# Feed-forward gate and up projections split into two signalled halves, with the second max-score pass moved between them on PE

A Trainium2 kernel in raw Bass, reviewed for correctness before it was run.

## The reference

~~~python
import numpy as np
import jax
import jax.numpy as jnp
def _softmax(x, axis=-1):
    return jax.nn.softmax(x, axis=axis)
def _gelu(x):
    return jax.nn.gelu(x, approximate=True)
def _silu(x):
    return jax.nn.silu(x)
def _sigmoid(x):
    return jax.nn.sigmoid(x)
def _layernorm(x, axis=-1, eps=1e-05):
    m = jnp.mean(x, axis=axis, keepdims=True)
    v = jnp.var(x, axis=axis, keepdims=True)
    return (x - m) / jnp.sqrt(v + eps)
def _scatter_add(tgt, idx, src, axis=0):
    return tgt.at[idx].add(src)
def _segment_sum(src, seg, n):
    return jax.ops.segment_sum(src, seg, n)
kernel_name = 'mk_seq_postln_d1_jaxref_r8_ff2d49'
def setup_inputs(seed: int=0):
    np.random.seed(seed)
    _w = jnp.asarray
    def _L0_attn_setup():
        import jax, jax.numpy as jnp
        import numpy as np
        B, S, D = (2, 256, 256)
        H, G = (16, 4)
        HD = D // H
        KV = HD * G
        key = jax.random.key(seed)
        ks = jax.random.split(key, 5)
        scale = 1.0 / np.sqrt(D)
        return {'x': jax.random.normal(ks[0], (B, S, D), dtype=jnp.float32), 'Wqkv': jax.random.normal(ks[1], (D, D + 2 * KV), dtype=jnp.float32) * scale, 'bqkv': jax.random.normal(ks[2], (D + 2 * KV,), dtype=jnp.float32) * 0.01, 'Wout': jax.random.normal(ks[3], (D, D), dtype=jnp.float32) * scale, 'bout': jax.random.normal(ks[4], (D,), dtype=jnp.float32) * 0.01}
    _L0_attn_in = _L0_attn_setup()
    def _L0_ffn_setup():
        import jax, jax.numpy as jnp
        import numpy as np
        GROUP_SIZE = 64
        def ternary_quant(w_fp32, g=GROUP_SIZE):
            w = w_fp32.astype(jnp.bfloat16)
            w_g = w.reshape(-1, g)
            scale = jnp.clip(jnp.mean(jnp.abs(w_g), axis=-1, keepdims=True), 1e-08, None)
            q = jnp.clip(jnp.round(w_g / scale), -1, 1)
            w_hat = (q * scale).reshape(w.shape)
            return w + jax.lax.stop_gradient(w_hat - w)
        def rms_norm(x):
            eps = jnp.finfo(x.dtype).eps.astype(jnp.float32)
            xf = x.astype(jnp.float32)
            inv = jax.lax.rsqrt(jnp.mean(xf * xf, axis=-1, keepdims=True) + eps)
            return (xf * inv).astype(x.dtype)
        key = jax.random.key(seed)
        k1, k2, k3 = jax.random.split(key, 3)
        B, S, D = (2, 256, 256)
        H = 4 * D
        x = jax.random.normal(k1, (B, S, D), dtype=jnp.float32).astype(jnp.bfloat16)
        w_gate_up = jax.random.normal(k2, (2 * H, D), dtype=jnp.float32) * 0.02
        w_proj = jax.random.normal(k3, (D, H), dtype=jnp.float32) * 0.02
        return {'x': x, 'w_gate_up': w_gate_up, 'w_proj': w_proj}
    _L0_ffn_in = _L0_ffn_setup()
    _d = {'L0_attn_x': _L0_attn_in['x'], 'L0_attn_Wqkv': _L0_attn_in['Wqkv'], 'L0_attn_bqkv': _L0_attn_in['bqkv'], 'L0_attn_Wout': _L0_attn_in['Wout'], 'L0_attn_bout': _L0_attn_in['bout'], 'L0_ffn_w_gate_up': _L0_ffn_in['w_gate_up'], 'L0_ffn_w_proj': _L0_ffn_in['w_proj']}
    _x0 = _d['L0_attn_x']
    _d['L0_attn_x'] = jax.random.normal(jax.random.fold_in(jax.random.key(seed), 1), (16, 256, 256), dtype=_x0.dtype)
    del _x0
    return _d
def reference(L0_attn_x, L0_attn_Wqkv, L0_attn_bqkv, L0_attn_Wout, L0_attn_bout, L0_ffn_w_gate_up, L0_ffn_w_proj):
    def _L0_attn_ref(x, Wqkv, bqkv, Wout, bout):
        import jax, jax.numpy as jnp
        import numpy as np
        B, S, D = (2, 256, 256)
        H, G = (16, 4)
        HD = D // H
        KV = HD * G
        b, s, _ = x.shape
        qkv = x @ Wqkv + bqkv
        q, k, v = jnp.split(qkv, [D, D + KV], axis=-1)
        q = q.reshape(b, s, H, HD)
        k = jnp.tile(k.reshape(b, s, G, HD), (1, 1, H // G, 1))
        v = jnp.tile(v.reshape(b, s, G, HD), (1, 1, H // G, 1))
        scores = jnp.einsum('bqhd,bkhd->bhqk', q, k) / HD
        prob = jax.nn.softmax(scores, axis=-1)
        out = jnp.einsum('bhqk,bkhd->bqhd', prob, v).reshape(b, s, D)
        return out @ Wout + bout
    def _L0_ffn_ref(x, w_gate_up, w_proj):
        import jax, jax.numpy as jnp
        import numpy as np
        GROUP_SIZE = 64
        def ternary_quant(w_fp32, g=GROUP_SIZE):
            w = w_fp32.astype(jnp.bfloat16)
            w_g = w.reshape(-1, g)
            scale = jnp.clip(jnp.mean(jnp.abs(w_g), axis=-1, keepdims=True), 1e-08, None)
            q = jnp.clip(jnp.round(w_g / scale), -1, 1)
            w_hat = (q * scale).reshape(w.shape)
            return w + jax.lax.stop_gradient(w_hat - w)
        def rms_norm(x):
            eps = jnp.finfo(x.dtype).eps.astype(jnp.float32)
            xf = x.astype(jnp.float32)
            inv = jax.lax.rsqrt(jnp.mean(xf * xf, axis=-1, keepdims=True) + eps)
            return (xf * inv).astype(x.dtype)
        wq_gu = ternary_quant(w_gate_up)
        gu = jnp.einsum('bsd,hd->bsh', x, wq_gu)
        gate, up = jnp.split(gu, 2, axis=-1)
        h = jax.nn.silu(gate) * up
        hn = rms_norm(h)
        wq_p = ternary_quant(w_proj)
        return jnp.einsum('bsh,dh->bsd', hn, wq_p)
    x = L0_attn_x
    x = _layernorm(x + _L0_attn_ref(x, L0_attn_Wqkv, L0_attn_bqkv, L0_attn_Wout, L0_attn_bout), axis=-1)
    x = _layernorm(x + _L0_ffn_ref(x, L0_ffn_w_gate_up, L0_ffn_w_proj), axis=-1)
    return x
_drawn_inputs = setup_inputs
def setup_inputs(seed=0):
    import zlib
    import numpy as np
    out = dict(_drawn_inputs(seed))
    spreads = {}
    factors = {'L0_attn_bqkv': 5.485, 'L0_attn_bout': 5.462}
    for name, (base, spread) in spreads.items():
        noise = np.random.default_rng([zlib.crc32(name.encode()), seed]).standard_normal(out[name].shape)
        drawn = base * np.exp(spread * noise) if base else spread * noise
        out[name] = jnp.asarray(drawn.astype(out[name].dtype))
    for name, factor in factors.items():
        out[name] = (out[name] * factor).astype(out[name].dtype)
    return out
~~~

## The kernel before

This version passed the check below.

Parts that the change does not touch are left out, as marked.

~~~python
from contextlib import ExitStack
import concourse.bass as bass
from concourse import mybir
ALU = mybir.AluOpType
ACT = mybir.ActivationFunctionType
AX = mybir.AxisListType
F32 = mybir.dt.float32
F32R = mybir.dt.float32r
BF16 = mybir.dt.bfloat16
P = 128
B, S, D = 16, 256, 256
H, G, HD = 16, 4, 16
KV = G * HD
F = 4 * D
TT = S // P
DT = D // P
FT = F // P
Q_GROUP = 64
LN_EPS = 1e-5
RMS_EPS = 2.0 ** -23
SLOTS = 8
LOAD_X, X_T, PROJ_Q, PROJ_K, SAVE_QK, STACK_QK, MAX0, PROJ_V = 0, 1, 2, 2, 3, 4, 6, 8
SHIFT_T = (11, 15)
EXP0 = 13
PV0 = EXP0 + 1
PV_COPY = (PV0 + 3, PV0 + 7)
PV_T = (20, 22)
LOAD_RES, ADD_BOUT, ATT_T, PROJ_O, LN1_APPLY, X1_T = 23, 24, 24, 25, 26, 27
FFN0 = 28
DOWN0 = FFN0 + 1
SUM_SQ, LN2_STATS, LN2_APPLY = 37, 38, 39
Y_COPY = DOWN0 + 7
STORE = 39
READ_W0, TURN_W0, WO_SPLIT = 1, 2, 14
LAST = SLOTS * B + STORE
LOOP_FROM, BODY = 48, 2 * SLOTS
LOOPS = (SLOTS * B - LOOP_FROM) // BODY
# ... lines 38 to 41 left out
class Step:
    def __init__(self, b, s, it):
        self.b, self.s, self.it = b, s, it
        self.par = b % 2
    def count(self, per, extra):
        v = per * self.b + extra
        assert self.it is None or v > 0
        return v if self.it is None else self.it * (2 * per) + v
    def count2(self, per, extra):
        v = per * (self.b // 2) + extra
        assert self.it is None or v > 0
        return v if self.it is None else self.it * per + v
    def seq(self):
        return self.b if self.it is None else self.it * 2 + self.b
class Slot:
    def __init__(self, t, it=None):
        self.t, self.it = t, it
    def once(self, offset):
        if (self.t - offset) % SLOTS:
            return None
        return self.chunk(offset)
    def chunk(self, offset):
        b, s = divmod(self.t - offset, SLOTS)
        if self.it is None and not 0 <= b < B:
            return None
        return Step(b, s, self.it)
def wait(eng, sem, value):
    if isinstance(value, int):
        if value > 0:
            eng.wait_ge(sem, value)
    else:
        eng.wait_ge(sem, value)
def run_slots(eng, slot):
    for t in range(LOOP_FROM):
        slot(Slot(t))
    with eng.Fori(0, LOOPS) as it:
        for t in range(BODY):
            slot(Slot(LOOP_FROM + t, it))
    for t in range(LOOP_FROM + BODY * LOOPS, LAST):
        slot(Slot(t))
def previous_use(slot, position, uses):
    for back in range(slot.t + 1):
        earlier = Slot(slot.t - back, slot.it)
        for use in sorted(uses, key=lambda u: -u[1]):
            st = earlier.once(use[0])
            if st and (back or use[1] < position):
                return st, use
    return None
def postln_layer(nc, x, Wqkv, bqkv, Wout, bout, w_gate_up, w_proj, out):
    ctx = ExitStack()
    with ctx:
        def sb(name, shape, dt=F32):
            return ctx.enter_context(nc.sbuf_tensor(name, shape, dt))
        def ps(name, shape, dt=F32):
            return ctx.enter_context(nc.psum_tensor(name, shape, dt))
        def sem(name):
            return ctx.enter_context(nc.semaphore(name))
        NGU = 2 * F // P
        wgu_raw = sb("wgu_raw", [P, NGU, D])
        wp_raw = sb("wp_raw", [P, DT, F])
        PW = 2 * D
        PG = PW // Q_GROUP
# ... lines 104 to 109 left out
        w_half = sb("w_half", [P, PG], BF16)
        wguT = sb("wguT", [P, DT, 2 * F], F32R)
        wpT = sb("wpT", [P, FT, D], F32R)
        wqkv = sb("wqkv", [P, DT, D + 2 * KV])
# ... lines 114 to 133 left out
        q_dram = nc.dram_tensor("q_dram", [2, 2, D, S], F32)
        k_dram = nc.dram_tensor("k_dram", [2, 2, KV, S], F32)
        SROWS = 4 * HD
        XROWS = SROWS + 2
# ... lines 138 to 154 left out
        x1 = sb("x1", [P, 2, TT, D])
        x1T = [sb(f"x1T_{n}", [P, 2, DT, S], F32R) for n in ("hi", "lo")]
        tanh = sb("tanh", [P, 2, S])
        gated = sb("gated", [P, 2, S])
# ... lines 159 to 172 left out
        exp_ps = ps("exp_ps", [P, TT, 2 * S])
        ffn_ps = ps("ffn_ps", [P, 2, S])
        down_ps = ps("down_ps", [P, TT, D])
        pv_ps = ps("pv_ps", [P, 2, S])
        misc_ps = [ps(f"misc{i}_ps", [P, 512]) for i in range(2)]
        w_loaded = [sem(f"w_loaded{i}") for i in range(3)]
        consts_made, k_ones = sem("consts_made"), sem("k_ones")
        w_act, w_red, w_dve, w_tr, w_ev = sem("w_act"), sem("w_red"), sem("w_dve"), sem("w_tr"), sem("w_ev")
        w_pool = sem("w_pool")
        wo_loaded, wo_hi, wo_split = sem("wo_loaded"), sem("wo_hi"), sem("wo_split")
        w_split_hi, w_split = sem("w_split_hi"), sem("w_split")
        x_loaded = [sem(f"x_loaded{i}") for i in range(2)]
        res_loaded = [sem(f"res_loaded{i}") for i in range(2)]
        xT_made, xT_hi, xT_lo = sem("xT_made"), sem("xT_hi"), sem("xT_lo")
        q_made, q_copied, q_lo = sem("q_made"), sem("q_copied"), sem("q_lo")
        k_made, k_copied, k_lo = sem("k_made"), sem("k_copied"), sem("k_lo")
        v_made, v_biased, v_copied = sem("v_made"), sem("v_biased"), sem("v_copied")
        qk_saved = [sem(f"qk_saved{i}") for i in range(2)]
        qk_stacked = [sem(f"qk_stacked{i}") for i in range(2)]
        max_scored, max_taken = sem("max_scored"), sem("max_taken")
        shift_turned, shift_split = sem("shift_turned"), sem("shift_split")
        shift_hi = sem("shift_hi")
        shift_loaded = [sem(f"shift_loaded{i}") for i in range(2)]
        exp_scored, exp_done = sem("exp_scored"), sem("exp_done")
        pv_done, pv_copied, pv_turned = sem("pv_done"), sem("pv_copied"), sem("pv_turned")
        den_done, att_done = sem("den_done"), sem("att_done")
        att_turned, attT_hi, attT_lo = sem("att_turned"), sem("attT_hi"), sem("attT_lo")
        bout_added, o_made = sem("bout_added"), sem("o_made")
        r1_done, bn1_done, var1_done, ve1_done, rstd1_done, x1_done = (
            sem("r1_done"), sem("bn1_done"), sem("var1_done"), sem("ve1_done"), sem("rstd1_done"), sem("x1_done"))
        x1_turned, x1T_hi, x1T_lo = sem("x1_turned"), sem("x1T_hi"), sem("x1T_lo")
        ffn_made, tanh_done, gated_done, h_done = sem("ffn_made"), sem("tanh_done"), sem("gated_done"), sem("h_done")
        h_hi, h_squared, h_lo, h_summed = sem("h_hi"), sem("h_squared"), sem("h_lo"), sem("h_summed")
        down_done, y_copied, sq_summed, ms_done, inv_done = (
            sem("down_done"), sem("y_copied"), sem("sq_summed"), sem("ms_done"), sem("inv_done"))
        r2_done, bn2_done, var2_done, ve2_done, rstd2_done, y_done = (
            sem("r2_done"), sem("bn2_done"), sem("var2_done"), sem("ve2_done"), sem("rstd2_done"), sem("y_done"))
        waited, sp_waited = sem("waited"), sem("sp_waited")
        stored = [sem(f"stored{i}") for i in range(2)]
        pieces = []
        for r in range(0, NGU, 2):
            pieces.append((wgu_raw[:, r:r + 2, :], 1, [a * D + k * P for k in range(DT) for a in range(2)],
                           wguT[:, :, r * P:(r + 2) * P]))
        for k in range(0, FT, 2):
            pieces.append((wp_raw[:, :, k * P:(k + 2) * P], 2, [r * 2 * P + a * P for a in range(2) for r in range(DT)],
                           wpT[:, k:k + 2, :]))
        turn_banks = (ffn_ps, down_ps)
        def piece(n, first):
            return n.t - first if n.it is None and 0 <= n.t - first < len(pieces) else None
        block = ctx.enter_context(nc.Block())
        @block.sync
        def _(sp):
            sp.dma_start(xn[:, 0], x[0].rearrange("(t p) d -> p t d", p=P)).then_inc(x_loaded[0], 16)
            sp.dma_start(wqkv[:], Wqkv.rearrange("(t p) n -> p t n", p=P)).then_inc(w_loaded[0], 16)
            with nc.allow_non_contiguous_dma("bias columns"):
                sp.dma_start(bq[:], bqkv[0:D].rearrange("(t p) -> p t", p=P)).then_inc(w_loaded[0], 16)
                sp.dma_start(bk[:], bqkv[D:D + KV].rearrange("(p o) -> p o", o=1)).then_inc(w_loaded[0], 16)
# ... lines 230 to 236 left out
            def slot(n):
                if n.it is None and n.t == STACK_QK + 1:
                    for g in range(G):
                        for i in range(2):
# ... lines 241 to 259 left out
                if st := n.once(STACK_QK):
                    sp_wait(qk_saved[st.par], st.count2(32, 32))
                    sp_wait(exp_scored, st.count(8, -8))
                    for c in range(4):
# ... lines 264 to 269 left out
                        ).then_inc(qk_stacked[st.par], 16)
                if (st := n.once(LOAD_X)) and not (st.it is None and st.b == 0):
                    sp_wait(xT_made, st.count(1, -1))
                    sp.dma_start(xn[:, st.par], x[st.seq()].rearrange("(t p) d -> p t d", p=P)
# ... lines 274 to 286 left out
        def _(pe):
            def products(dst, lhs, rhs, start=True, stop=True):
                pairs = list(zip(lhs, rhs))
                for i, (a, b) in enumerate(pairs):
                    last = pe.matmul(dst, a, b, start=start and i == 0, stop=stop and i == len(pairs) - 1)
                return last
            pe.wait_ge(consts_made, 3)
            def turn_weights(c):
                pe.wait_ge(w_pool, 2 * (c + 1))
                if c >= 2:
                    pe.wait_ge(w_ev, c - 1)
                flat = w_hat[:, c % 2].rearrange("p g e -> p (g e)")
                for i, at in enumerate(pieces[c][2]):
                    last = pe.transpose(turn_banks[c % 2][:].rearrange("p a b -> p (a b)").bitcast(BF16)[:, i * P:(i + 1) * P],
                                        flat[:, at:at + P], ident_bf[:])
                last.then_inc(w_tr, 1)
            misc_users = [
                [(PROJ_V, 0, v_copied, 1, 1), (X_T, 0, xT_lo, 1, 1), (PROJ_Q, 0, q_copied, 1, 1),
                 (SHIFT_T[0], 0, shift_split, 2, 1), (PV_T[0], 0, att_done, 4, 2), (PV_T[1], 0, att_done, 4, 4)],
                [(ATT_T, 0, attT_lo, 1, 1), (PROJ_O, 0, r1_done, 1, 1), (PROJ_K, 0, k_copied, 1, 1),
                 (X1_T, 0, x1T_lo, 1, 1), (SUM_SQ, 0, ms_done, 1, 1), (SHIFT_T[1], 0, shift_split, 2, 2)]]
            def use_misc(n, bank):
                if found := previous_use(n, 0, misc_users[bank]):
                    st, (_, _, released, per, extra) = found
                    wait(pe, released, st.count(per, extra))
            def max_scores(st, i):
                if i == 0:
                    wait(pe, qk_stacked[st.par], st.count2(128, 128))
                wait(pe, max_taken, st.count(16, 2 * st.s + i))
                head = first_head(st.s) + 4 * i
                for t in range(TT):
                    last = pe.matmul(max_ps[:, t, :], q_st[0:SROWS, st.par, head, t * P:(t + 1) * P],
                                     k_st[0:SROWS, st.par, st.s % 4, :], start=True, stop=True)
                last.then_inc(max_scored, 1)
            def exp_scores(st):
                wait(pe, shift_loaded[st.s // 4], st.count(32, 32))
                wait(pe, exp_done, st.count(8, st.s))
                for t in range(TT):
                    last = pe.matmul(exp_ps[:, t, :], k_st[:, st.par, st.s % 4, t * P:(t + 1) * P],
                                     q_st[:, st.par, first_head(st.s):first_head(st.s) + 5:4, :], start=True, stop=True)
                last.then_inc(exp_scored, 1)
            def gate_up(st):
                wait(pe, x1T_lo, st.count(1, 1))
                if st.it is None and st.b == 0 and st.s == 0:
                    pe.wait_ge(w_ev, len(pieces))
                wait(pe, h_done, st.count(8, st.s))
                for half in range(2):
                    c = half * F + st.s * P
                    last = products(ffn_ps[:, half, :],
                                    [wguT[:, k, c:c + P] for k in range(DT) for _ in range(2)],
                                    [x1T[a][:, st.par, k, :] for k in range(DT) for a in range(2)])
                last.then_inc(ffn_made, 1)
            def down(st):
                wait(pe, h_lo, st.count(8, st.s + 1))
                wait(pe, h_hi, st.count(8, st.s + 1))
                if st.s == 0:
                    wait(pe, y_copied, st.count(1, 0))
                for t in range(TT):
                    for a in range(2):
                        last = pe.matmul(down_ps[:, t, :], h_p[a][:, st.s % 2, t * P:(t + 1) * P], wpT[:, st.s, :],
                                         start=(st.s == 0 and t == 0 and a == 0), stop=(st.s == FT - 1 and a == 1),
                                         skip_group_check=True)
                last.then_inc(down_done, 1)
            def times_v(st):
                wait(pe, exp_done, st.count(8, st.s + 1))
                wait(pe, v_copied, st.count(1, 1))
                if st.s % 4 == 0:
                    wait(pe, pv_copied, st.count(2, st.s // 4))
                g = st.s % 4
                for t in range(TT):
                    for i in range(2):
                        r = 32 * quadrant(g, i)
                        last = pe.matmul(pv_ps[r:r + 32, g // 2, :], v_ones[:, st.par, t, g, :],
                                         probs[:, st.s % 2, t, i, :], start=(t == 0), stop=(t == TT - 1),
                                         tile_position=(0, r))
                last.then_inc(pv_done, 1)
            def turn(bank, src, done):
                for i, blk in enumerate(src):
                    last = pe.transpose(misc_ps[bank][:, i * P:(i + 1) * P], blk, ident[:])
                last.then_inc(done, 1)
            def turn_maxima(st, half):
                wait(pe, max_taken, st.count(16, 8 * half + 8))
                pe.transpose(misc_ps[half][0:H * TT // 2, 0:P], row_max[:, st.par, half * H:(half + 1) * H], ident[:]
                             ).then_inc(shift_turned, 1)
            def slot(n):
                if st := n.chunk(MAX0):
                    if st.it is None and st.b == 0 and st.s == 0:
                        pe.wait_ge(k_ones, 1)
                    max_scores(st, 0)
                if st := n.chunk(EXP0):
                    exp_scores(st)
                if st := n.chunk(FFN0):
                    gate_up(st)
                if st := n.once(PROJ_V):
                    use_misc(n, 0)
                    wait(pe, xT_lo, st.count(1, 1))
                    for t in range(TT):
                        last = products(misc_ps[0][:, t * 2 * KV:(t + 1) * 2 * KV],
                                        [xT[a][:, k, t * P:(t + 1) * P] for k in range(DT) for a in range(2)],
                                        [wv_p[:, k] for k in range(DT) for _ in range(2)])
                    last.then_inc(v_made, 1)
                if st := n.once(X_T):
                    use_misc(n, 0)
                    wait(pe, x_loaded[st.par], st.count2(16, 16))
                    turn(0, [xn[:, st.par, t, k * P:(k + 1) * P] for k in range(DT) for t in range(TT)], xT_made)
                if st := n.once(PROJ_Q):
                    use_misc(n, 0)
                    wait(pe, xT_lo, st.count(1, 1))
                    wait(pe, w_split, 1)
                    for m in range(DT):
                        last = products(misc_ps[0][:, m * S:(m + 1) * S],
                                        [wqkv_p[c][:, k, m * P:(m + 1) * P] for k in range(DT) for c in range(2) for _ in range(2)],
                                        [xT[a][:, k, :] for k in range(DT) for _ in range(2) for a in range(2)])
                    last.then_inc(q_made, 1)
                if st := n.once(SHIFT_T[0]):
                    use_misc(n, 0)
                    turn_maxima(st, 0)
                for half in range(2):
                    if st := n.once(PV_T[half]):
                        use_misc(n, 0)
                        wait(pe, pv_copied, st.count(2, half + 1))
                        turn(0, [pv_sb[:, g, t * P:(t + 1) * P] for g in range(2) for t in range(TT)], pv_turned)
                if st := n.chunk(MAX0):
                    max_scores(st, 1)
                if st := n.chunk(PV0):
                    times_v(st)
                if st := n.once(ATT_T):
                    use_misc(n, 1)
                    wait(pe, att_done, st.count(4, 4))
                    turn(1, [att[:, t, m * P:(m + 1) * P] for m in range(DT) for t in range(TT)], att_turned)
                if st := n.once(PROJ_O):
                    use_misc(n, 1)
                    wait(pe, attT_lo, st.count(1, 1))
                    wait(pe, wo_split, 1)
                    for t in range(TT):
                        last = products(misc_ps[1][:, t * D:(t + 1) * D],
                                        [attT[a][:, m, t * P:(t + 1) * P] for m in range(DT) for a in range(2) for _ in range(2)],
                                        [wo_p[c][:, m, :] for m in range(DT) for _ in range(2) for c in range(2)])
                    last.then_inc(o_made, 1)
                if st := n.once(PROJ_K):
                    use_misc(n, 1)
                    last = products(misc_ps[1][0:KV, 0:S],
                                    [wqkv_p[c][:, k, D:D + KV] for k in range(DT) for c in range(2) for _ in range(2)],
                                    [xT[a][:, k, :] for k in range(DT) for _ in range(2) for a in range(2)])
                    last.then_inc(k_made, 1)
                if st := n.once(X1_T):
                    use_misc(n, 1)
                    wait(pe, x1_done, st.count(TT, TT))
                    turn(1, [x1[:, st.par, t, k * P:(k + 1) * P] for k in range(DT) for t in range(TT)], x1_turned)
# ... lines 436 to 442 left out
                if st := n.once(SHIFT_T[1]):
                    use_misc(n, 1)
                    turn_maxima(st, 1)
                if st := n.chunk(DOWN0):
                    down(st)
                if (c := piece(n, TURN_W0)) is not None:
                    turn_weights(c)
            run_slots(pe, slot)
        @block.scalar
        def _(act):
            act.wait_ge(w_loaded[0], 16 * 4)
            act.activation(wqkv_p[0][:], wqkv[:], ACT.Identity).then_inc(w_split_hi, 1)
            act.activation(bq_s[:], bq[:], ACT.Identity, scale=1.0 / HD).then_inc(w_split_hi, 1)
            act.activation(wv_p[:, :, 0, :], wqkv[:, :, D + KV:], ACT.Identity).then_inc(w_split_hi, 1)
            act.wait_ge(w_split_hi, 3)
            def read_weights(c):
                raw, load = pieces[c][0:2]
                act.wait_ge(w_loaded[load], 16)
                if c >= 2:
                    act.wait_ge(w_pool, 2 * (c - 1))
                flat = w_bf[:, c % 2].rearrange("p g e -> p (g e)")
                act.activation(flat.rearrange("p (a b) -> p a b", a=2), raw, ACT.Identity).then_inc(w_act, 1)
                act.wait_ge(w_act, 3 * c + 1)
                act.activation(w_abs[:, c % 2].rearrange("p g e -> p (g e)"), flat, ACT.Abs).then_inc(w_act, 1)
                act.activation(w_sign[:, c % 2].rearrange("p g e -> p (g e)"), flat, ACT.Sign).then_inc(w_act, 1)
            def high(dst, src):
                return act.activation(dst, src, ACT.Identity)
            def both(bank):
                return misc_ps[bank][:].rearrange("p (k t) -> p k t", k=2)
            def slot(n):
                if st := n.chunk(EXP0):
                    wait(act, exp_scored, st.count(8, st.s + 1))
                    wait(act, pv_done, st.count(8, st.s - 1))
                    act.activation(probs[:, st.s % 2], exp_ps[:], ACT.Exp).then_inc(exp_done, 1)
                if st := n.chunk(FFN0):
                    wait(act, ffn_made, st.count(8, st.s + 1))
                    wait(act, gated_done, st.count(8, st.s - 1))
                    act.activation(tanh[:, st.s % 2, :], ffn_ps[:, 0, :], ACT.Tanh, scale=0.5).then_inc(tanh_done, 1)
                if st := n.once(X_T):
                    wait(act, xT_made, st.count(1, 1))
                    wait(act, v_made, st.count(1, 0))
                    high(xT[0][:], both(0)).then_inc(xT_hi, 1)
                if st := n.once(PROJ_Q):
                    wait(act, q_made, st.count(1, 1))
                    wait(act, q_lo, st.count(1, 0))
                    if st.it is not None or st.b > 0:
                        wait(act, qk_saved[1 - st.par], Step(st.b - 1, 0, st.it).count2(32, 32))
                    for m in range(DT):
                        for dst in (q_f[:, m, :], q_p[:, 0, m, :]):
                            last = act.activation(dst, misc_ps[0][:, m * S:(m + 1) * S], ACT.Identity,
                                                  bias=bq_s[:, m:m + 1], scale=1.0 / HD)
                    last.then_inc(q_copied, 1)
                if st := n.chunk(FFN0):
                    wait(act, h_done, st.count(8, st.s + 1))
                    wait(act, down_done, st.count(8, st.s - 1))
                    high(h_p[0][:, st.s % 2, :], h_f[:, st.s % 2, :]).then_inc(h_hi, 1)
                    if st.s == 0:
                        wait(act, sq_summed, st.count(1, -1))
                        dst = sq_sum[:, st.par, :]
                    else:
                        wait(act, h_summed, st.count(FT - 1, max(st.s - 2, 0)))
                        dst = h_sq[:, st.s % 2, :]
                    act.activation(dst, h_f[:, st.s % 2, :], ACT.Square).then_inc(h_squared, 1)
                for half in range(2):
                    if st := n.once(PV_COPY[half]):
                        wait(act, pv_done, st.count(8, 4 * half + 4))
                        wait(act, pv_turned, st.count(2, half))
                        act.activation(pv_sb[:], pv_ps[:], ACT.Identity).then_inc(pv_copied, 1)
                if st := n.once(X1_T):
                    wait(act, x1_turned, st.count(1, 1))
                    wait(act, ffn_made, st.count(8, -8))
                    high(x1T[0][:, st.par], both(1)).then_inc(x1T_hi, 1)
                if st := n.once(ATT_T):
                    wait(act, att_turned, st.count(1, 1))
                    wait(act, o_made, st.count(1, 0))
                    high(attT[0][:], both(1)).then_inc(attT_hi, 1)
                if st := n.once(PROJ_K):
                    wait(act, k_made, st.count(1, 1))
                    wait(act, k_lo, st.count(1, 0))
                    for dst in (k_f[:], k_p[:, 0, :]):
                        last = act.activation(dst, misc_ps[1][0:KV, 0:S], ACT.Identity, bias=bk[:, 0:1])
                    last.then_inc(k_copied, 1)
                if st := n.once(Y_COPY):
                    wait(act, down_done, st.count(8, 8))
                    wait(act, r2_done, st.count(TT, 0))
                    act.activation(y_sb[:], down_ps[:], ACT.Identity).then_inc(y_copied, 1)
                if (c := piece(n, READ_W0)) is not None:
                    read_weights(c)
                if n.it is None and n.t == WO_SPLIT:
                    act.wait_ge(wo_loaded, 16 * (2 * G + 1))
                    act.activation(wo_p[0][:], wo[:], ACT.Identity).then_inc(wo_hi, 1)
            run_slots(act, slot)
        @block.vector
        def _(dve):
            dve.memset(k_st[SROWS:XROWS].bitcast(F32), 1.0).then_inc(k_ones, 1)
            dve.wait_ge(w_split_hi, 3)
# ... lines 539 to 543 left out
            def both(bank):
                return misc_ps[bank][:].rearrange("p (k t) -> p k t", k=2)
            def take_maximum(st, i):
                wait(dve, max_scored, st.count(16, 2 * st.s + i + 1))
                if st.s == 0 and i == 0:
                    wait(dve, shift_turned, st.count(2, -2))
                head = first_head(st.s) + 4 * i
                dve.tensor_reduce(row_max[:, st.par, head * TT:(head + 1) * TT], max_ps[:], AX.X, ALU.max
                                  ).then_inc(max_taken, 1)
            def shift_rows(st, half):
# ... lines 554 to 556 left out
                wait(dve, shift_loaded[half], st.count(32, 0))
                dve.tensor_scalar(hi[:], src, -1.0, None, ALU.mult).then_inc(shift_hi, 1)
                wait(dve, shift_hi, st.count(2, half + 1))
                dve.scalar_tensor_tensor(lo[:], src, -1.0, hi[:].bitcast(F32), ALU.mult, ALU.subtract
                                         ).then_inc(shift_split, 1)
            def tern_weights(c):
                dve.wait_ge(w_act, 3 * c + 3)
                dve.tensor_reduce(w_sum[:], w_abs[:, c % 2], AX.X, ALU.add).then_inc(w_red, 1)
                dve.wait_ge(w_red, 3 * c + 1)
                dve.tensor_scalar(w_scale[:], w_sum[:], 1.0 / Q_GROUP, 1e-8, ALU.mult, ALU.max).then_inc(w_red, 1)
                dve.wait_ge(w_red, 3 * c + 2)
                dve.tensor_scalar(w_half[:], w_scale[:], 0.5, None, ALU.mult).then_inc(w_red, 1)
                dve.wait_ge(w_red, 3 * c + 3)
                if c >= 2:
                    dve.wait_ge(w_tr, c - 1)
                half = w_half[:].unsqueeze(2).broadcast_to([P, PG, Q_GROUP])
                scale = w_scale[:].unsqueeze(2).broadcast_to([P, PG, Q_GROUP])
                hat = w_hat[:, c % 2]
                for i, (a, b, op) in enumerate(((w_abs[:, c % 2], half, ALU.is_gt), (hat, scale, ALU.mult),
                                                (hat, w_sign[:, c % 2], ALU.mult))):
                    if i:
                        dve.wait_ge(w_dve, 3 * c + i)
                    dve.tensor_tensor(hat, a, b, op).then_inc(w_dve, 1)
            def slot(n):
                if st := n.chunk(MAX0):
                    take_maximum(st, 0)
                if st := n.chunk(FFN0):
                    wait(dve, tanh_done, st.count(8, st.s + 1))
                    dve.scalar_tensor_tensor(gated[:, st.s % 2, :], tanh[:, st.s % 2, :], 1.0, ffn_ps[:, 0, :],
                                             ALU.add, ALU.mult).then_inc(gated_done, 1)
                    wait(dve, gated_done, st.count(8, st.s + 1))
                    wait(dve, h_lo, st.count(8, st.s - 1))
                    wait(dve, h_squared, st.count(8, st.s - 1))
                    dve.tensor_tensor(h_f[:, st.s % 2, :], gated[:, st.s % 2, :], ffn_ps[:, 1, :], ALU.mult
                                      ).then_inc(h_done, 1)
                if st := n.once(PROJ_V):
                    wait(dve, v_made, st.count(1, 1))
                    v = misc_ps[0][:, 0:TT * 2 * KV].rearrange("p (t c n) -> p t c n", t=TT, c=2)
                    for t in range(TT):
                        dve.tensor_tensor(v_f[:, t, :], v[:, t, 0, :], bv[:], ALU.add).then_inc(v_biased, 1)
                    wait(dve, v_biased, st.count(TT, TT))
                    wait(dve, pv_done, st.count(8, -8))
                    for t in range(TT):
                        last = dve.tensor_tensor(
                            v_ones[:, st.par, t, :, 0:HD], v_f[:, t, :].rearrange("p (g d) -> p g d", g=G),
                            v[:, t, 1, :].rearrange("p (g d) -> p g d", g=G), ALU.add)
                    last.then_inc(v_copied, 1)
                if st := n.once(X_T):
                    wait(dve, xT_hi, st.count(1, 1))
                    low(xT[1][:], both(0), xT[0][:]).then_inc(xT_lo, 1)
                if st := n.once(SHIFT_T[0]):
                    shift_rows(st, 0)
                for half in range(2):
                    if st := n.once(PV_T[half]):
                        pv = misc_ps[0][:].rearrange("p (g t j e) -> p g t j e", g=2, t=TT, j=4)
                        rec = den_r[:].rearrange("p (g t j) -> p g t j", g=2, t=TT)
                        wait(dve, pv_turned, st.count(2, half + 1))
                        wait(dve, att_done, st.count(4, 2 * half))
                        dve.reciprocal(rec.rearrange("p g t j -> p (g t) j"),
                                       pv.rearrange("p g t j e -> p (g t) j e")[:, :, :, HD]).then_inc(den_done, 1)
                        wait(dve, den_done, st.count(2, half + 1))
                        if half == 0:
                            wait(dve, att_turned, st.count(1, 0))
                        for i in range(2):
                            dve.tensor_tensor(
                                att[:].rearrange("p t (h i j d) -> p t h i j d", h=2, i=2, j=4)[:, :, half, i],
                                pv[:, i, :, :, 0:HD],
                                rec[:, i].unsqueeze(3).broadcast_to([P, TT, 4, HD]), ALU.mult).then_inc(att_done, 1)
                if st := n.chunk(MAX0):
                    take_maximum(st, 1)
                if st := n.once(PROJ_K):
                    wait(dve, k_copied, st.count(1, 1))
                    low(k_p[:, 1, :], k_f[:], k_p[:, 0, :]).then_inc(k_lo, 1)
                if st := n.once(SHIFT_T[1]):
                    shift_rows(st, 1)
                if st := n.once(SUM_SQ):
                    wait(dve, sq_summed, st.count(1, 1))
                    dve.tensor_scalar(ms[:], misc_ps[1][:, 0:TT], 1.0 / F, 4.0 * RMS_EPS, ALU.mult, ALU.add
                                      ).then_inc(ms_done, 1)
                if st := n.once(ATT_T):
                    wait(dve, attT_hi, st.count(1, 1))
                    low(attT[1][:], both(1), attT[0][:]).then_inc(attT_lo, 1)
                if st := n.once(PROJ_O):
                    wait(dve, o_made, st.count(1, 1))
                    wait(dve, bout_added, st.count(1, 1))
                    dve.tensor_tensor(r1[:], both(1), res[:, st.par], ALU.add).then_inc(r1_done, 1)
                    wait(dve, r1_done, st.count(1, 1))
                    for t in range(TT):
                        dve.bn_stats(st1[:, t, :], r1[:, t, :]).then_inc(bn1_done, 1)
                    wait(dve, bn1_done, st.count(TT, TT))
                    dve.sem_inc(waited, 1)
                    for t in range(TT):
                        dve.bn_aggr(mv1[:, t, :], st1[:, t, :]).then_inc(var1_done, 1)
                if st := n.once(X1_T):
                    wait(dve, x1T_hi, st.count(1, 1))
                    low(x1T[1][:, st.par], both(1), x1T[0][:, st.par]).then_inc(x1T_lo, 1)
                if st := n.once(LN1_APPLY):
                    wait(dve, rstd1_done, st.count(1, 1))
# ... lines 655 to 670 left out
                if st := n.once(LN2_APPLY):
                    wait(dve, rstd2_done, st.count(1, 1))
                    wait(dve, stored[st.par], st.count2(16, 0))
                    for t in range(TT):
                        dve.tensor_scalar(y_out[:, st.par, t, :], r2[:, t, :], mv2[:, t, 0:1], rstd2[:, t:t + 1],
                                          ALU.subtract, ALU.mult).then_inc(y_done, 1)
                if (c := piece(n, READ_W0)) is not None:
                    tern_weights(c)
                if (c := piece(n, TURN_W0)) is not None:
                    dve.wait_ge(w_tr, c + 1)
                    dve.tensor_copy(pieces[c][3], turn_banks[c % 2][:].rearrange("p a b -> p (a b)").bitcast(BF16)[:, 0:4 * P]
                                    .rearrange("p (k t) -> p k t", k=2)).then_inc(w_ev, 1)
                if n.it is None and n.t == WO_SPLIT:
                    dve.wait_ge(wo_hi, 1)
                    dve.tensor_tensor(wo_p[1][:], wo[:], wo_p[0][:].bitcast(F32), ALU.subtract).then_inc(wo_split, 1)
            run_slots(dve, slot)
        @block.gpsimd
        def _(pool):
# ... lines 689 to 700 left out
            def slot(n):
                if st := n.chunk(FFN0):
                    wait(pool, h_hi, st.count(8, st.s + 1))
                    wait(pool, down_done, st.count(8, st.s - 1))
# ... lines 705 to 711 left out
                if st := n.once(PROJ_Q):
                    wait(pool, q_copied, st.count(1, 1))
                    pool.tensor_tensor(q_p[:, 1], q_f[:], q_p[:, 0].bitcast(F32), ALU.subtract).then_inc(q_lo, 1)
                if (c := piece(n, READ_W0)) is not None:
                    pool.wait_ge(w_dve, 3 * (c + 1))
                    hat = w_hat[:, c % 2]
# ... lines 718 to 720 left out
                if st := n.once(ADD_BOUT):
                    if st.it is None and st.b == 0:
                        pool.wait_ge(wo_loaded, 16 * (2 * G + 1))
                    wait(pool, res_loaded[st.par], st.count2(16, 16))
# ... lines 725 to 741 left out
_INS = ["L0_attn_x", "L0_attn_Wqkv", "L0_attn_bqkv", "L0_attn_Wout", "L0_attn_bout", "L0_ffn_w_gate_up",
        "L0_ffn_w_proj"]
def kernel(**inputs):
# ... lines 745 to 750 left out
    for name in _INS:
        a = _np.ascontiguousarray(inputs[name])
        arrays[f"in_{name}_dram"] = a
        args.append(nc.dram_tensor(f"in_{name}_dram", a.shape, _mybir.dt.from_np(a.dtype), kind="ExternalInput").ap())
    out = nc.dram_tensor("out_0_dram", (B, S, D), _mybir.dt.float32, kind="ExternalOutput").ap()
# ... lines 756 to 759 left out
~~~

## The change

The change lets ScalarE start the tanh of the gate half as soon as that half's matmuls finish, instead of waiting for the up half too. `ffn_made` becomes `gate_made` and `up_made`, and `gate_up` is called once per half. The second `max_scores` pass runs on TensorE between the halves, and VectorE takes both maxima back to back, so max-score work fills the gap. VectorE waits on `up_made` only before the multiply that reads the up half.

~~~diff
--- before.py
+++ after.py
@@ -200,9 +200,9 @@
         bout_added, o_made = sem("bout_added"), sem("o_made")
         r1_done, bn1_done, var1_done, ve1_done, rstd1_done, x1_done = (
             sem("r1_done"), sem("bn1_done"), sem("var1_done"), sem("ve1_done"), sem("rstd1_done"), sem("x1_done"))
         x1_turned, x1T_hi, x1T_lo = sem("x1_turned"), sem("x1T_hi"), sem("x1T_lo")
-        ffn_made, tanh_done, gated_done, h_done = sem("ffn_made"), sem("tanh_done"), sem("gated_done"), sem("h_done")
+        gate_made, up_made, tanh_done, gated_done, h_done = sem("gate_made"), sem("up_made"), sem("tanh_done"), sem("gated_done"), sem("h_done")
         h_hi, h_squared, h_lo, h_summed = sem("h_hi"), sem("h_squared"), sem("h_lo"), sem("h_summed")
         down_done, y_copied, sq_summed, ms_done, inv_done = (
             sem("down_done"), sem("y_copied"), sem("sq_summed"), sem("ms_done"), sem("inv_done"))
         r2_done, bn2_done, var2_done, ve2_done, rstd2_done, y_done = (
@@ -324,19 +324,19 @@
                 for t in range(TT):
                     last = pe.matmul(exp_ps[:, t, :], k_st[:, st.par, st.s % 4, t * P:(t + 1) * P],
                                      q_st[:, st.par, first_head(st.s):first_head(st.s) + 5:4, :], start=True, stop=True)
                 last.then_inc(exp_scored, 1)
-            def gate_up(st):
-                wait(pe, x1T_lo, st.count(1, 1))
-                if st.it is None and st.b == 0 and st.s == 0:
-                    pe.wait_ge(w_ev, len(pieces))
-                wait(pe, h_done, st.count(8, st.s))
-                for half in range(2):
-                    c = half * F + st.s * P
-                    last = products(ffn_ps[:, half, :],
-                                    [wguT[:, k, c:c + P] for k in range(DT) for _ in range(2)],
-                                    [x1T[a][:, st.par, k, :] for k in range(DT) for a in range(2)])
-                last.then_inc(ffn_made, 1)
+            def gate_up(st, half):
+                if half == 0:
+                    wait(pe, x1T_lo, st.count(1, 1))
+                    if st.it is None and st.b == 0 and st.s == 0:
+                        pe.wait_ge(w_ev, len(pieces))
+                    wait(pe, h_done, st.count(8, st.s))
+                c = half * F + st.s * P
+                last = products(ffn_ps[:, half, :],
+                                [wguT[:, k, c:c + P] for k in range(DT) for _ in range(2)],
+                                [x1T[a][:, st.par, k, :] for k in range(DT) for a in range(2)])
+                last.then_inc(gate_made if half == 0 else up_made, 1)
             def down(st):
                 wait(pe, h_lo, st.count(8, st.s + 1))
                 wait(pe, h_hi, st.count(8, st.s + 1))
                 if st.s == 0:
@@ -375,9 +375,13 @@
                     max_scores(st, 0)
                 if st := n.chunk(EXP0):
                     exp_scores(st)
                 if st := n.chunk(FFN0):
-                    gate_up(st)
+                    gate_up(st, 0)
+                if st := n.chunk(MAX0):
+                    max_scores(st, 1)
+                if st := n.chunk(FFN0):
+                    gate_up(st, 1)
                 if st := n.once(PROJ_V):
                     use_misc(n, 0)
                     wait(pe, xT_lo, st.count(1, 1))
                     for t in range(TT):
@@ -405,10 +409,8 @@
                     if st := n.once(PV_T[half]):
                         use_misc(n, 0)
                         wait(pe, pv_copied, st.count(2, half + 1))
                         turn(0, [pv_sb[:, g, t * P:(t + 1) * P] for g in range(2) for t in range(TT)], pv_turned)
-                if st := n.chunk(MAX0):
-                    max_scores(st, 1)
                 if st := n.chunk(PV0):
                     times_v(st)
                 if st := n.once(ATT_T):
                     use_misc(n, 1)
@@ -474,9 +476,9 @@
                     wait(act, exp_scored, st.count(8, st.s + 1))
                     wait(act, pv_done, st.count(8, st.s - 1))
                     act.activation(probs[:, st.s % 2], exp_ps[:], ACT.Exp).then_inc(exp_done, 1)
                 if st := n.chunk(FFN0):
-                    wait(act, ffn_made, st.count(8, st.s + 1))
+                    wait(act, gate_made, st.count(8, st.s + 1))
                     wait(act, gated_done, st.count(8, st.s - 1))
                     act.activation(tanh[:, st.s % 2, :], ffn_ps[:, 0, :], ACT.Tanh, scale=0.5).then_inc(tanh_done, 1)
                 if st := n.once(X_T):
                     wait(act, xT_made, st.count(1, 1))
@@ -509,9 +511,9 @@
                         wait(act, pv_turned, st.count(2, half))
                         act.activation(pv_sb[:], pv_ps[:], ACT.Identity).then_inc(pv_copied, 1)
                 if st := n.once(X1_T):
                     wait(act, x1_turned, st.count(1, 1))
-                    wait(act, ffn_made, st.count(8, -8))
+                    wait(act, up_made, st.count(8, -8))
                     high(x1T[0][:, st.par], both(1)).then_inc(x1T_hi, 1)
                 if st := n.once(ATT_T):
                     wait(act, att_turned, st.count(1, 1))
                     wait(act, o_made, st.count(1, 0))
@@ -579,13 +581,15 @@
                     dve.tensor_tensor(hat, a, b, op).then_inc(w_dve, 1)
             def slot(n):
                 if st := n.chunk(MAX0):
                     take_maximum(st, 0)
+                    take_maximum(st, 1)
                 if st := n.chunk(FFN0):
                     wait(dve, tanh_done, st.count(8, st.s + 1))
                     dve.scalar_tensor_tensor(gated[:, st.s % 2, :], tanh[:, st.s % 2, :], 1.0, ffn_ps[:, 0, :],
                                              ALU.add, ALU.mult).then_inc(gated_done, 1)
                     wait(dve, gated_done, st.count(8, st.s + 1))
+                    wait(dve, up_made, st.count(8, st.s + 1))
                     wait(dve, h_lo, st.count(8, st.s - 1))
                     wait(dve, h_squared, st.count(8, st.s - 1))
                     dve.tensor_tensor(h_f[:, st.s % 2, :], gated[:, st.s % 2, :], ffn_ps[:, 1, :], ALU.mult
                                       ).then_inc(h_done, 1)
@@ -621,10 +625,8 @@
                             dve.tensor_tensor(
                                 att[:].rearrange("p t (h i j d) -> p t h i j d", h=2, i=2, j=4)[:, :, half, i],
                                 pv[:, i, :, :, 0:HD],
                                 rec[:, i].unsqueeze(3).broadcast_to([P, TT, 4, HD]), ALU.mult).then_inc(att_done, 1)
-                if st := n.chunk(MAX0):
-                    take_maximum(st, 1)
                 if st := n.once(PROJ_K):
                     wait(dve, k_copied, st.count(1, 1))
                     low(k_p[:, 1, :], k_f[:], k_p[:, 0, :]).then_inc(k_lo, 1)
                 if st := n.once(SHIFT_T[1]):
~~~

## The check

The check is the build for the chip, then a run in the instruction-level simulator with its race detector on. The run must end, and the outputs must be finite and agree with the reference within bounds. The ways it can end:

A. it passes
B. a data race: two accesses to the same memory (SBUF, PSUM or DRAM) that nothing orders, a PSUM bank conflict among them
C. a semaphore race: a wait that different increments can meet, or an increment or clear that is not ordered with a wait and can change what the wait sees
D. deadlock or hang: instructions wait on each other for ever, whether the build finds the cycle, the simulator stops, or the run times out
E. NaN or inf turns up in an output or on the way
F. wrong values: finite, but they differ from the reference by more than the check allows
G. a read of memory that was never written or still holds another tile's data, or an access out of bounds
H. the build refuses the kernel: no space, an operand or instruction that the hardware rules do not allow, or a check of the builder such as low-precision accumulation
I. the chip stops the program with an error

## The review, before the run

**Least trusted place: the PSUM bank behind `ffn_ps`.** `ffn_ps = ps("ffn_ps", [P, 2, S])` holds 2 × 256 fp32 per partition, which is 2048 bytes, exactly one bank. The gate half is columns 0–255 and the up half columns 256–511, on the same 128 partitions and so in all four quadrants. The Trainium skill's page "PSUM — Partial Sum Buffer" says a TensorE write and a ScalarE or VectorE access to one bank and quadrant collide even at disjoint columns.

Before the change, `ffn_made` came after both halves, so ACT's tanh was ordered after every write to the bank. DVE followed through `tanh_done`, and PE came back only after `h_done`.

Now ACT waits for `gate_made` at 8b+s+1 and reads `ffn_ps[:, 0, :]`. PE goes on to `gate_up(st, 1)`, which writes `ffn_ps[:, 1, :]`. All of `gate_up`'s waits sit under `if half == 0:`, so the up half waits on nothing ACT does.

The only wait PE meets between the halves is `max_taken` in `max_scores(st, 1)`. DVE raises that before it looks at `tanh_done`, so it orders nothing against the tanh.

DVE's `scalar_tensor_tensor` also reads `ffn_ps[:, 0, :]` before `wait(dve, up_made, ...)`, so it is unordered with the same PE writes.

Could timing hide this? FFN chunks occupy slots 28 to 155, MAX chunks 6 to 133 and EXP chunks 13 to 140. In slots 141–155 no max pass separates the halves, and ACT has no exp ahead of the tanh. `gate_made` therefore releases the tanh just as PE streams the four up matmuls (DT × 2, N = 256) into the same bank. The overlap is real as well as unordered.

The other banks in the code shown keep bank-wide ordering: `max_ps` by `max_taken`, `exp_ps` by `exp_done`, `pv_ps` by `pv_copied`, `down_ps` by `y_copied`, and the misc banks by `use_misc`.

**Checked and found safe**

- Reuse of `ffn_ps` across chunks: the gate half waits `h_done` at 8b+s, which follows the last DVE read of the previous chunk. The up half follows in PE order.
- Accumulation: the up half's `start=True` clears the bank's written bits, but the gate group has already stopped and nothing accumulates onto it later.
- `up_made` in DVE: one increment per chunk against 8b+s+1, before the read of `ffn_ps[:, 1, :]`.
- `x1T` reuse: ACT waits `up_made` at 8b−8. `up_made` follows `gate_made` in PE order, so it covers both halves' reads of batch b−2.
- Max counts: `max_scores(st, 1)` waits 16b+2s+1, and `take_maximum(st, 1)` waits `max_scored` at 16b+2s+2. Both engines keep the order 0 then 1.
- Deadlock: DVE's second maximum needs PE to pass `exp_scores` and the gate half. Those need `exp_done`, `shift_loaded`, `x1T_lo` and `h_done` from earlier slots. PE's second max pass needs only DVE's first maximum, so no cycle forms.
- `turn_maxima` at slots 11 and 15 needs 8 and 16 maxima, finished in slots 9 and 13.
- Lost transitive ordering: PE's next `max_scores` no longer trails DVE's PROJ_V, X_T and PV_T work. Those hand-offs have their own waits (`v_copied`, `xT_lo`, `att_done`, `shift_split`).
- Shapes, dtypes and arithmetic are unchanged. One extra semaphore is no concern against the 256 on the core, of which some are reserved.

If the detector looked only at overlapping bytes, the disjoint columns would let this pass. The check names bank conflicts explicitly.

A 12%, B 81%, C 2%, D 2%, E 0%, F 1%, G 0%, H 1%, I 1%

Forecast: B

## The result

The version failed with a data race.

~~~text
PsumBankConflict: PSUM bank conflict (core 0): Activation READ(ffn_ps) and the earlier PE WRITE(ffn_ps) both use PSUM bank 3, partitions 0-31, and nothing orders them: the earlier instruction is PE instruction #409 and engine Activation is only synchronized with PE instructions through #403. Two engines may not access one 2048-byte PSUM bank within the same 32-partition quadrant at the same time, reads included and whether or not their bytes overlap (here partitions 0-127 on PE and 0-127 on Activation): the bank is one single-ported RAM per partition and the hardware does not arbitrate. On trn2 the NEFF runs to completion and NRT reports TRAINIUM_NC_ERROR_TYPE_PSUM_COLLISION (NRT_EXEC_COMPLETED_WITH_ERR, code 1004), a colliding read can return corrupted data and a colliding Activation or DVE write is mostly dropped; measured for every pairing of a PE write, an Activation read or write and a DVE read or write in one block, clean across quadrants and across banks. Order the two with a semaphore wait, or put them on different banks. (neuron-cc's scheduler fences such pairs, in a pass concourse does not run; Tile serializes the accesses to each PSUM bank.)
Prior Instruction I-987 :  PE Matmult out=[dt.float32@ffn_ps_set+256:[[512, 128], [1, 256]]] in=[dt.float32r@x1T_lo_set+256:[[1024, 128], [1, 256]], dt.float32r@wguT_set+3072:[[4096, 128], [1, 128]]] start_tensor_calc=False stop_tensor_calc=True tile_size=(128, 128) tile_position=(0, 0)  update:S[up_made]++1
Current Instruction I-3739 : ACT Activation wait:S[gate_made]>=1 out=[dt.float32@tanh_set:[[512, 128], [1, 256]]] in=[dt.float32@ffn_ps_set:[[512, 128], [1, 256]], 0, 0.5, 0] func=ActivationFunctionType.Tanh  update:S[tanh_done]++1
~~~

## The repair

A later version passed the same check. Against the failing version:

~~~diff
--- before.py
+++ after.py
@@ -195,19 +195,19 @@
         shift_loaded = [sem(f"shift_loaded{i}") for i in range(2)]
         exp_scored, exp_done = sem("exp_scored"), sem("exp_done")
         pv_done, pv_copied, pv_turned = sem("pv_done"), sem("pv_copied"), sem("pv_turned")
         den_done, att_done = sem("den_done"), sem("att_done")
         att_turned, attT_hi, attT_lo = sem("att_turned"), sem("attT_hi"), sem("attT_lo")
         bout_added, o_made = sem("bout_added"), sem("o_made")
         r1_done, bn1_done, var1_done, ve1_done, rstd1_done, x1_done = (
             sem("r1_done"), sem("bn1_done"), sem("var1_done"), sem("ve1_done"), sem("rstd1_done"), sem("x1_done"))
         x1_turned, x1T_hi, x1T_lo = sem("x1_turned"), sem("x1T_hi"), sem("x1T_lo")
-        gate_made, up_made, tanh_done, gated_done, h_done = sem("gate_made"), sem("up_made"), sem("tanh_done"), sem("gated_done"), sem("h_done")
+        ffn_made, tanh_done, gated_done, h_done = sem("ffn_made"), sem("tanh_done"), sem("gated_done"), sem("h_done")
         h_hi, h_squared, h_lo, h_summed = sem("h_hi"), sem("h_squared"), sem("h_lo"), sem("h_summed")
         down_done, y_copied, sq_summed, ms_done, inv_done = (
             sem("down_done"), sem("y_copied"), sem("sq_summed"), sem("ms_done"), sem("inv_done"))
         r2_done, bn2_done, var2_done, ve2_done, rstd2_done, y_done = (
             sem("r2_done"), sem("bn2_done"), sem("var2_done"), sem("ve2_done"), sem("rstd2_done"), sem("y_done"))
         waited, sp_waited = sem("waited"), sem("sp_waited")
         stored = [sem(f"stored{i}") for i in range(2)]
         pieces = []
         for r in range(0, NGU, 2):
@@ -329,19 +329,20 @@
                 if half == 0:
                     wait(pe, x1T_lo, st.count(1, 1))
                     if st.it is None and st.b == 0 and st.s == 0:
                         pe.wait_ge(w_ev, len(pieces))
                     wait(pe, h_done, st.count(8, st.s))
                 c = half * F + st.s * P
                 last = products(ffn_ps[:, half, :],
                                 [wguT[:, k, c:c + P] for k in range(DT) for _ in range(2)],
                                 [x1T[a][:, st.par, k, :] for k in range(DT) for a in range(2)])
-                last.then_inc(gate_made if half == 0 else up_made, 1)
+                if half == 1:
+                    last.then_inc(ffn_made, 1)
             def down(st):
                 wait(pe, h_lo, st.count(8, st.s + 1))
                 wait(pe, h_hi, st.count(8, st.s + 1))
                 if st.s == 0:
                     wait(pe, y_copied, st.count(1, 0))
                 for t in range(TT):
                     for a in range(2):
                         last = pe.matmul(down_ps[:, t, :], h_p[a][:, st.s % 2, t * P:(t + 1) * P], wpT[:, st.s, :],
                                          start=(st.s == 0 and t == 0 and a == 0), stop=(st.s == FT - 1 and a == 1),
@@ -471,19 +472,19 @@
                 return act.activation(dst, src, ACT.Identity)
             def both(bank):
                 return misc_ps[bank][:].rearrange("p (k t) -> p k t", k=2)
             def slot(n):
                 if st := n.chunk(EXP0):
                     wait(act, exp_scored, st.count(8, st.s + 1))
                     wait(act, pv_done, st.count(8, st.s - 1))
                     act.activation(probs[:, st.s % 2], exp_ps[:], ACT.Exp).then_inc(exp_done, 1)
                 if st := n.chunk(FFN0):
-                    wait(act, gate_made, st.count(8, st.s + 1))
+                    wait(act, ffn_made, st.count(8, st.s + 1))
                     wait(act, gated_done, st.count(8, st.s - 1))
                     act.activation(tanh[:, st.s % 2, :], ffn_ps[:, 0, :], ACT.Tanh, scale=0.5).then_inc(tanh_done, 1)
                 if st := n.once(X_T):
                     wait(act, xT_made, st.count(1, 1))
                     wait(act, v_made, st.count(1, 0))
                     high(xT[0][:], both(0)).then_inc(xT_hi, 1)
                 if st := n.once(PROJ_Q):
                     wait(act, q_made, st.count(1, 1))
                     wait(act, q_lo, st.count(1, 0))
@@ -506,19 +507,19 @@
                         dst = h_sq[:, st.s % 2, :]
                     act.activation(dst, h_f[:, st.s % 2, :], ACT.Square).then_inc(h_squared, 1)
                 for half in range(2):
                     if st := n.once(PV_COPY[half]):
                         wait(act, pv_done, st.count(8, 4 * half + 4))
                         wait(act, pv_turned, st.count(2, half))
                         act.activation(pv_sb[:], pv_ps[:], ACT.Identity).then_inc(pv_copied, 1)
                 if st := n.once(X1_T):
                     wait(act, x1_turned, st.count(1, 1))
-                    wait(act, up_made, st.count(8, -8))
+                    wait(act, ffn_made, st.count(8, -8))
                     high(x1T[0][:, st.par], both(1)).then_inc(x1T_hi, 1)
                 if st := n.once(ATT_T):
                     wait(act, att_turned, st.count(1, 1))
                     wait(act, o_made, st.count(1, 0))
                     high(attT[0][:], both(1)).then_inc(attT_hi, 1)
                 if st := n.once(PROJ_K):
                     wait(act, k_made, st.count(1, 1))
                     wait(act, k_lo, st.count(1, 0))
                     for dst in (k_f[:], k_p[:, 0, :]):
@@ -582,19 +583,18 @@
             def slot(n):
                 if st := n.chunk(MAX0):
                     take_maximum(st, 0)
                     take_maximum(st, 1)
                 if st := n.chunk(FFN0):
                     wait(dve, tanh_done, st.count(8, st.s + 1))
                     dve.scalar_tensor_tensor(gated[:, st.s % 2, :], tanh[:, st.s % 2, :], 1.0, ffn_ps[:, 0, :],
                                              ALU.add, ALU.mult).then_inc(gated_done, 1)
                     wait(dve, gated_done, st.count(8, st.s + 1))
-                    wait(dve, up_made, st.count(8, st.s + 1))
                     wait(dve, h_lo, st.count(8, st.s - 1))
                     wait(dve, h_squared, st.count(8, st.s - 1))
                     dve.tensor_tensor(h_f[:, st.s % 2, :], gated[:, st.s % 2, :], ffn_ps[:, 1, :], ALU.mult
                                       ).then_inc(h_done, 1)
                 if st := n.once(PROJ_V):
                     wait(dve, v_made, st.count(1, 1))
                     v = misc_ps[0][:, 0:TT * 2 * KV].rearrange("p (t c n) -> p t c n", t=TT, c=2)
                     for t in range(TT):
                         dve.tensor_tensor(v_f[:, t, :], v[:, t, 0, :], bv[:], ALU.add).then_inc(v_biased, 1)
~~~

## Which parts matter

Each of these was run through the same check:

- only the part of the repair at lines 591 to 591 (from `wait(dve, up_made, st.count(8, st.s + 1))`) of the failing version: failed with a data race, as before

## Why

**The fault.** `ffn_ps = ps("ffn_ps", [P, 2, S])` takes 2 × 256 fp32 per partition, which is 2048 bytes, one PSUM bank. The gate half is columns 0–255 and the up half columns 256–511. Both cover all 128 partitions, so they share the bank in every quadrant.

The change released ScalarE after the gate half alone: `last.then_inc(gate_made if half == 0 else up_made, 1)` on TensorE and `wait(act, gate_made, st.count(8, st.s + 1))` on ScalarE. TensorE still had `gate_up(st, 1)` to run into the same bank. Nothing makes that second half wait for the tanh, or the tanh for the second half.

**The message, counted out.** The wait value `gate_made>=1` is `count(8, 0 + 1)` with b = 0, s = 0. The prior matmul reads `wguT_set+3072`: k = 1 gives 2 × F = 2048, and half 1 gives F = 1024, so s × 128 is 0. It is therefore the up half of the first FFN chunk, in slot 28. It writes `ffn_ps_set+256` and increments `up_made`.

With `stop_tensor_calc=True` it is the last of that half's four matmuls. The max pass active in slot 28 adds TT = 2 matmuls between the halves. Six instructions after the last gate matmul fits the message: synchronized through #403, conflict at #409.

The max pass does not help. Its `max_taken` wait is met by VectorE before VectorE waits on `tanh_done`, so it tells TensorE nothing about that chunk's tanh.

By the code, VectorE's `scalar_tensor_tensor` has the same hole. It reads `ffn_ps[:, 0, :]` after `tanh_done` but before `wait(dve, up_made, ...)`. The run reports only the ScalarE pair.

**What the repair does.** Two edits together remove the race. TensorE increments `ffn_made` only under `if half == 1:`, and ScalarE waits on it with `wait(act, ffn_made, st.count(8, st.s + 1))`. Matmuls complete in program order, so that increment stands for both halves. Tanh, then gated (through `tanh_done`), then the h multiply all follow every write of that chunk to the bank. TensorE re-enters only after `h_done`. This is a real ordering, not a silenced check. Its price is the overlap the change wanted: tanh again waits for the up half.

**What is not the cure.**

- Dropping `wait(dve, up_made, st.count(8, st.s + 1))` was run alone and failed with a data race as before. In the full repair it has to go, since nothing increments `up_made` any more, and no wait need replace it, because `tanh_done` already implies `ffn_made`.
- In X1_T, swapping `up_made` for `ffn_made` in the `count(8, -8)` wait only follows the rename. Both count one per chunk, at the end of the up half.
- The split `gate_up(st, half)`, the moved `max_scores(st, 1)` and the back-to-back `take_maximum` calls all remain in the passing version, so they are not the fault by themselves.

**Not settled.** No run shows the repair with the VectorE wait kept and renamed to `ffn_made`. By the code that should pass (not run). Left on `up_made`, which the repaired TensorE code no longer increments, it could never be met. Two banks, one per half, would keep the overlap (not run). The printed declarations, plus one bank for `max_ps` inferred from its use, already fill all eight banks, so one would have to be freed.

## On a chip

It would do harm on a chip whenever the tanh or gated read overlaps the up-half matmuls: the Trainium skill's page "PSUM — Partial Sum Buffer" says such a pair raises `PSUM_COLLISION` (status 1004) and colliding reads mostly return wrong data, disjoint columns included. How often the two would overlap here is not shown by any run.

## The review in hindsight

The review was right in cause, place and letter. The deciding step was the size: "2048 bytes, exactly one bank", joined with "in all four quadrants". That turned two column ranges that look disjoint into one shared resource.

It then closed the likely escape, the `max_taken` wait between the halves, by noting that "DVE raises that before it looks at `tanh_done`". The tool agrees: it says that nothing orders the two, and that ScalarE was synchronized only through #403, six instructions short of the conflicting matmul.

The search for slots 141–155, where timing makes overlap likely, was not needed. The report came in the first FFN chunk, slot 28, where a max pass does stand between the halves and an exp is queued on ScalarE, because the detector judges ordering rather than timing.

The VectorE read it also named is a sound reading of the code, though the run stopped at ScalarE. Its safe items on the `x1T` reuse wait, the moved max pass and the back-to-back maxima agree with the passing repair, which keeps them all, the first under the name `ffn_made`.

## What to carry to other kernels

When one completion semaphore is split so that a reader can start on part of a PSUM tile, work out the tile's bytes per partition first. If the part still being written lies in the same 2 KiB bank and shares a quadrant, the reader must wait for the last write, or the remaining writes must wait for the reader, even though the columns are disjoint. A wait that happens to sit between the two writes does not put the second write after the reader unless its setter is the reader or has itself waited for it, directly or through others. To keep such an overlap, the halves need different banks or different quadrants.
